# A change to a kernel

A Trainium2 kernel in raw Bass. Each change is traced through the code before it is run; then its result is given, and at the end why.

## The inputs

From the reference program:

~~~python
kernel_name = 'mk_macaron_d1_jaxref_r8_70c780'
~~~

The reference program's inputs, by name, type and shape:

~~~text
L0_attn_x: float32 [4, 1024, 128]
L0_attn_Wq: float32 [128, 128]
L0_attn_bq: float32 [128]
L0_attn_Wk: float32 [128, 128]
L0_attn_bk: float32 [128]
L0_attn_Wv: float32 [128, 128]
L0_attn_bv: float32 [128]
L0_attn_Wp: float32 [128, 128]
L0_attn_bp: float32 [128]
L0_ffn_wqkv: float32 [2, 128, 1536]
L0_ffn_q_scale: float32 [2, 64]
L0_ffn_k_scale: float32 [2, 64]
L0_ffn_wo: float32 [2, 512, 128]
L0_ffn_ln_g: float32 [2, 128]
L0_ffn_ln_b: float32 [2, 128]
L0_ffn_w1: float32 [2, 128, 682]
L0_ffn_b1: float32 [2, 682]
L0_ffn_w2: float32 [2, 341, 128]
L0_ffn_b2: float32 [2, 128]
~~~

## The kernel

This version passes the check below. Parts that the changes do not touch are left out, as marked.

~~~python
from contextlib import ExitStack
import numpy as np
import concourse.bass as bass
from concourse import mybir
FP32 = mybir.dt.float32
BF16 = mybir.dt.bfloat16
ALU = mybir.AluOpType
ACT = mybir.ActivationFunctionType
AX = mybir.AxisListType
P = 128
B, T, C = 4, 1024, 128
NT = T // P
LAYERS = 2
FH, FD, WIN = 8, 64, 64
PAIRS = FH // 2
INNER = FH * FD
# ... lines 17 to 34 left out
def rotary_tables():
    half = np.arange(0, FD, 2, dtype=np.float32)
# ... lines 37 to 83 left out
class LayerNorm:
# ... lines 85 to 125 left out
    def vector(self, dve):
        nc, m, N = self.nc, self.m, B * T // 512
        for n in range(N):
            dve.wait_ge(self.rstd_ready, n + 1)
            nc.vector.tensor_tensor(self.dst(n), m.bank[n % 4][:, :], self.rstd[:, n % 2, :], ALU.mult).then_inc(self.normed, 1)
# ... lines 131 to 144 left out
def setup_phase(nc, m, a, dst, binary, small_in, aw_in):
    ctx = ExitStack()
    with ctx:
        def sb(name, shape, dt=FP32):
            return ctx.enter_context(nc.sbuf_tensor(name, shape, dt))
        def sem(name):
            return semaphore(nc, m, ctx, name)
# ... lines 152 to 158 left out
        zeroed = sem("su_zeroed")
        x_in = sem("su_x_in")
        c_in = sem("su_c_in")
        w_in = sem("su_w_in")
        qkv_in = sem("su_qkv_in")
        t_in = sem("su_t_in")
        binary_out = sem("su_binary_out")
        summed, signs, scaled, turned, weights = (sem(f"su_{s}") for s in ("summed", "signs", "scaled", "turned", "weights"))
# ... lines 167 to 169 left out
        ready = sem("su_ready")
        x_tr = sem("su_x_tr")
        x_ev = sem("su_x_ev")
        bias_mm = sem("su_bias_mm")
        bias_done = sem("su_bias_done")
        tables = sem("su_tables")
# ... lines 176 to 181 left out
        def _(sp):
# ... lines 183 to 186 left out
            sp.wait_ge(zeroed, 1)
# ... lines 188 to 203 left out
        def _(pool):
# ... lines 205 to 208 left out
            nc.gpsimd.memset(m.mean_ones[:, :], 1.0 / C).then_inc(zeroed, 1)
            for i, name in enumerate(("Wq", "Wk", "Wv", "Wp")):
                pool.dma_start(w[:, i, :], a["L0_attn_" + name]).then_inc(aw_in, 16)
            pool.wait_ge(zeroed, 1)
# ... lines 213 to 220 left out
        def _(act):
            for q, name in enumerate(("L0_ffn_q_scale", "L0_ffn_k_scale")):
                rows = a[name].rearrange("(a l) d -> a l d", a=1)
                act.dma_start(scales[:, 0, :, q, :], rows.broadcast_to([P, LAYERS, FD])).then_inc(t_in, 16)
                for h in range(2):
                    o = 32 * h
                    act.dma_start(scales[:, 1, :, q, 32 - o:64 - o],
                                  rows[:, :, o:o + 32].broadcast_to([P, LAYERS, 32])).then_inc(t_in, 16)
            act.dma_start(base[:, :, :, :, :], a["rot"].rearrange("a p t q d -> p a t q d")).then_inc(t_in, 16)
# ... lines 230 to 233 left out
        def _(dve):
# ... lines 235 to 239 left out
            for n in range(B * NT // 4):
                dve.wait_ge(x_tr, n + 1)
                nc.vector.tensor_copy(m.X[:, n * 512:(n + 1) * 512], m.bank[n % 4][:, :]).then_inc(x_ev, 1)
# ... lines 243 to 256 left out
            for l in range(LAYERS):
                for k in range(2):
                    nc.vector.tensor_tensor(
                        m.tab[:, (l * 2 + k) * NT:(l * 2 + k + 1) * NT, :], base[:, k, :, :, :].rearrange("p t q d -> p t (q d)"),
                        scales[:, k, l, :, :].rearrange("p q d -> p (q d)").unsqueeze(1).broadcast_to([P, NT, 2 * FD]),
                        ALU.mult)
            dve.wait_ge(bias_mm, 1)
            dve.wait_ge(small_in, 16 * small_total)
            nc.vector.tensor_tensor(m.b1_all[:, :, :], m.bank[7][0:HC, 0:LAYERS * 2 * CH].rearrange("p (l k) -> p l k", l=LAYERS),
                                    b1_raw[:, :, :], ALU.add)
            for l in range(LAYERS):
                last = nc.vector.tensor_scalar(m.w_all[:, l, 512:512 + 2 * CH * HC], m.w_all[:, l, 512:512 + 2 * CH * HC],
                                               ln_g[:, l:l + 1], None, ALU.mult)
            last.then_inc(tables, 1)
        @block.tensor
        def _(pe):
            pe.wait_ge(ready, 1)
            for n in range(B * NT // 4):
# ... lines 275 to 278 left out
                for i in range(4):
                    last = nc.tensor.transpose(m.bank[n % 4][:, i * P:(i + 1) * P], x_rows[:, 4 * n + i, :], m.ident[:, :])
                last.then_inc(x_tr, 1)
            pe.wait_ge(x_ev, B * NT // 4)
            pe.wait_ge(zeroed, 1)
            norm.tensor(pe)
            pe.wait_ge(scaled, 1)
            for i in range(4):
                last = nc.tensor.transpose(m.bank[6][:, i * P:(i + 1) * P], w[:, i, :], m.ident[:, :])
# ... lines 288 to 296 left out
def ffn_phase(nc, m, name):
    ctx = ExitStack()
    with ctx:
        def sb(n, shape, dt=FP32):
            return ctx.enter_context(nc.sbuf_tensor(f"{name}_{n}", shape, dt))
        def sem(n):
            return semaphore(nc, m, ctx, f"{name}_{n}")
        hT = sb("hT", [P, B, P])
        rot = [sb(f"rot{b}", [P, 2 * INNER]) for b in range(B)]
        rot2 = [sb(f"rot2{i}", [P, 2 * INNER]) for i in range(2)]
        sq = [sb(f"sq{i}", [P, 2 * INNER]) for i in range(2)]
        ss = sb("ss", [P, B, 2 * FH])
        ssc = sb("ssc", [P, B, 2 * FH])
        log_ss = sb("log_ss", [P, B, 2 * FH])
        rnorm = sb("rnorm", [P, B, 2 * FH])
# ... lines 312 to 321 stand in the diff
        hn = sb("hn", [P, B * P])
        u = sb("u", [HC, CH, B * P])
        zeroed, x1_zero, x1_before, sums_seen = (sem(s) for s in ("zeroed", "x1_zero", "x1_before", "sums_seen"))
        ht_staged = [sem(f"ht_staged{i}") for i in range(2)]
        kprev_done, vprev_done, vmix_done = ([sem(f"{s}{b}") for b in range(B)]
# ... lines 327 to 338 stand in the diff
         lv_ready, rstd_ready, hn_ready, w2_ready, out_done) = [sem(s) for s in per_it]
        a_ready, g_ready, gelu_done, u_ready = sem("a_ready"), sem("g_ready"), sem("gelu_done"), sem("u_ready")
        block = ctx.enter_context(nc.Block())
        qk_pair = m.psum[:, 0:2, :]
        def pair(b):
            return m.psum[:, 2 + 2 * (b % 2):4 + 2 * (b % 2), :]
        V_BANK = A_BANK = m.bank[6]
# ... lines 346 to 348 left out
        class Tile:
            def __init__(self, l, t, it):
                self.l, self.t, self.it = l, t, it
                self.later = (t + NT - 1) // NT
            def cur(self, b):
                return self.it * B + (B + b + 1)
            def prev(self, b):
                return self.it * B + (b + 1)
            def now(self):
                return self.it + 2
            def before(self):
                return self.it + 1
            def chunk(self, k):
                return self.it * CH + (k + 1)
            def copied(self, copies=1):
                return self.it * (16 * copies) + 16 * copies
        def tile(it):
            return Tile(it // NT, it % NT, it)
        def turns(engine, turn, before_layer=None):
            turn(None, None, tile(0))
            turn(tile(0), None, tile(1))
            for l in range(LAYERS):
                last = l == LAYERS - 1
                if before_layer is not None:
                    before_layer(l)
                with engine.Fori(0, NT - 2 if last else NT) as t:
                    def ahead(k):
                        it = t + (l * NT + k)
                        return Tile(l, t + k, it) if last else Tile(it // NT, it % NT, it)
                    turn(ahead(1), Tile(l, t, t + l * NT), ahead(2))
            turn(tile(LAYERS * NT - 1), tile(LAYERS * NT - 2), None)
# ... lines 380 to 386 stand in the diff
            def project_qk(n, b):
                pe.wait_ge(ht_staged[b // 2], n.copied(2))
                pe.wait_ge(rot_done, n.cur(b) - 1)
                pe.wait_ge(sq_ready, n.cur(b) - 1)
                for i in range(2):
                    last = nc.tensor.matmul(qk_pair[:, i, :], hT[:, b, :],
                                            m.wqkv[:, bass.ds(n.l, 1), i * INNER:(i + 1) * INNER].rearrange("p a n -> p (a n)"),
                                            start=True, stop=True)
                last.then_inc(qk_ready, 1)
            def project_v(n, b):
                pe.wait_ge(v_evicted, n.cur(b) - 1)
                nc.tensor.matmul(V_BANK[:, :], hT[:, b, :],
                                 m.wqkv[:, bass.ds(n.l, 1), 2 * INNER:3 * INNER].rearrange("p a n -> p (a n)"),
                                 start=True, stop=True).then_inc(v_ready, 1)
            def turn_qk(n, b):
                pe.wait_ge(k_ready, n.cur(b))
                pe.wait_ge(ot_evicted, n.cur(b) - 2)
                for i in range(8):
                    last = nc.tensor.transpose(pair(b)[:, i // 4, (i % 4) * P:(i % 4 + 1) * P],
                                               rot[b][:, i * P:(i + 1) * P], m.ident[:, :])
                last.then_inc(tr_ready, 1)
            def scores(n, b):
                pe.wait_ge(qk_evicted, n.cur(b))
                for h2 in range(2):
                    nc.tensor.matmul(pair(b)[:, h2, :].rearrange("p (j n) -> p j n", j=PAIRS), m.ident_b[:, :],
                                     m.mask[:, bass.ds(n.later, 1), :].broadcast_to([P, PAIRS, P]),
                                     start=True, stop=False, skip_group_check=True)
                for j in range(PAIRS):
                    for h2 in range(2):
                        for w in range(2):
                            half = slice(FD * h2, FD * h2 + FD)
                            last = nc.tensor.matmul(
                                pair(b)[WIN * w:WIN * (w + 1), h2, j * P:(j + 1) * P],
                                qkT[b][half, 0, j, WIN * (w + 1):WIN * (w + 2)],
                                qkT[b][half, 1, j, WIN * w:WIN * (w + 2)],
# ... lines 422 to 428 stand in the diff
                last.then_inc(pt_ready, 1)
            def outputs(n, b):
                pe.wait_ge(pt_evicted, n.cur(b))
                pe.wait_ge(v_evicted, n.cur(b))
# ... lines 433 to 449 stand in the diff
                for k in range(4):
                    last = nc.tensor.matmul(G_BANK[:, :], m.w_all[:, f.l, k * P:(k + 1) * P],
                                            oT[:, k, :, :].rearrange("p b t -> p (b t)"), start=k == 0, stop=k == 3)
                last.then_inc(wo_ready, 1)
            def centre(f):
                pe.wait_ge(h2_staged, f.now())
                nc.tensor.matmul(G_BANK[:, :], m.centre[:, :], h2[:, :, :].rearrange("p b t -> p (b t)"),
                                 start=True, stop=True).then_inc(cen_ready, 1)
            def variance(f, n):
                if n:
                    pe.wait_ge(v_evicted, n.cur(B - 1))
                pe.wait_ge(csq_ready, f.now())
                nc.tensor.matmul(A_BANK[:, :], m.mean_ones[:, :], hn[:, :], start=True, stop=True).then_inc(var_ready, 1)
            def gated(f, k, alone=False):
                a_bank, g_bank = ag_banks(k, alone)
                if k == 0:
                    pe.wait_ge(hn_ready, f.now())
                elif not alone:
                    pe.wait_ge(u_ready, f.chunk(k - 1))
                nc.tensor.matmul(a_bank[0:HC, :], m.w_all[:, f.l, 512 + k * HC:512 + (k + 1) * HC],
                                 hn[:, :], start=True, stop=True).then_inc(a_ready, 1)
                nc.tensor.matmul(g_bank[0:HC, :], m.w_all[:, f.l, 512 + (CH + k) * HC:512 + (CH + k + 1) * HC],
                                 hn[:, :], start=True, stop=True).then_inc(g_ready, 1)
# ... lines 473 to 476 left out
                    last = nc.tensor.matmul(G_BANK[:, :], m.w_all[0:HC, f.l, 512 + 2 * CH * HC + k * P:512 + 2 * CH * HC + (k + 1) * P],
                                            u[:, k, :], start=k == 0, stop=k == CH - 1)
                last.then_inc(w2_ready, 1)
            def turn(n, f, x):
# ... lines 481 to 512 stand in the diff
                    gated(f, 0, n is None)
                if x:
# ... lines 515 to 530 stand in the diff
                if f:
# ... lines 532 to 547 stand in the diff
            for s in (sq_ready, v_evicted, rn_log, rn_ready, qk_evicted, p_ready, pt_evicted, ot_evicted):
                act.sem_inc(s, B)
            for s in (csq_ready, lv_ready, rstd_ready, h2_staged):
                act.sem_inc(s, 1)
            for b in range(B):
                act.sem_inc(vmix_done[b], 16)
            def squares(n, b):
                act.wait_ge(qk_ready, n.cur(b))
# ... lines 556 to 568 stand in the diff
                nc.scalar.activation(log_ss[:, b, :], ssc[:, b, :], ACT.Ln).then_inc(rn_log, 1)
                act.wait_ge(rn_log, n.cur(b))
                act.wait_ge(k_ready, n.prev(b))
                nc.scalar.activation(rnorm[:, b, :], log_ss[:, b, :], ACT.Exp, scale=-0.5).then_inc(rn_ready, 1)
            def evict_qk(n, b):
                if isinstance(n.it, int):
                    act.wait_ge(zeroed, 1)
                act.wait_ge(tr_ready, n.cur(b))
                act.wait_ge(s_ready, n.prev(b))
                act.wait_ge(kprev_done[b], n.copied())
                nc.scalar.activation(qkT[b][:, :, :, WIN:3 * WIN], pair(b).rearrange("p q (j i) -> p q j i", j=PAIRS),
                                     ACT.Copy).then_inc(qk_evicted, 1)
            def exponentials(n, b):
                act.wait_ge(shift_ready, n.cur(b))
                nc.scalar.activation(rot[b][:, :], rot[b][:, :], ACT.Exp).then_inc(p_ready, 1)
            def evict_probs(n, b):
                act.wait_ge(pt_ready, n.cur(b))
                act.wait_ge(pv_ready, n.cur(b) - 2)
# ... lines 587 to 593 stand in the diff
            def shift_tokens(f):
                act.wait_ge(x1_done, f.now())
                act.wait_ge(cen_ready, f.before())
                nc.scalar.activation(h2[0:64, :, :], x1[0:64, :, 1:P + 1], ACT.Copy)
                nc.scalar.activation(h2[64:128, :, :], x1[64:128, :, 0:P], ACT.Copy).then_inc(h2_staged, 1)
            def square_centred(f):
                act.wait_ge(cen_ready, f.now())
                nc.scalar.activation(hn[:, :], G_BANK[:, :], ACT.Square).then_inc(csq_ready, 1)
            def deviation(f):
                act.wait_ge(var_ready, f.now())
                nc.scalar.activation(hn[:, :], A_BANK[:, :], ACT.Ln, bias=m.eps[:, :]).then_inc(lv_ready, 1)
                act.wait_ge(lv_ready, f.now())
                nc.scalar.activation(hn[:, :], hn[:, :], ACT.Exp, scale=-0.5).then_inc(rstd_ready, 1)
            def gelu(f, k, alone=False):
                act.wait_ge(g_ready, f.chunk(k))
                nc.scalar.activation(u[:, k, :], ag_banks(k, alone)[1][0:HC, :], ACT.Gelu,
                                     bias=m.b1_all[:, f.l, CH + k:CH + k + 1]).then_inc(gelu_done, 1)
# ... lines 611 to 661 stand in the diff
                    values(x, 1)
                if n:
                    evict_probs(n, 3)
# ... lines 665 to 678 stand in the diff
            nc.vector.memset(x1[:, :, :], 0.0).then_inc(x1_zero, 1)
            dve.sem_inc(out_done, NT)
            def before_layer(l):
                dve.wait_ge(out_done, l * NT + NT)
# ... lines 683 to 685 left out
            def rotate(n, b):
                qk = qk_pair.rearrange("p q (h d) -> p q h d", h=FH)
                dve.wait_ge(sq_ready, n.cur(b))
                dve.wait_ge(pt_ready, n.prev(b))
                one = m.tab[:, bass.ds(n.l * (2 * NT) + n.t, 1), :].rearrange("p a (q d) -> p (a q) d", q=2).unsqueeze(2).broadcast_to([P, 2, FH, FD])
                nc.vector.tensor_tensor(rot[b][:, :].rearrange("p (q h d) -> p q h d", q=2, h=FH), qk, one, ALU.mult)
                dve.wait_ge(add_done, n.cur(b) - 2)
                two = m.tab[:, bass.ds(n.l * (2 * NT) + n.t + NT, 1), :].rearrange("p a (q d) -> p (a q) d", q=2).unsqueeze(2).broadcast_to([P, 2, FH, FD])
                dst = rot2[b % 2][:, :].rearrange("p (q h d) -> p q h d", q=2, h=FH)
                for i in range(2):
                    last = nc.vector.tensor_tensor(dst[:, :, :, 32 * i:32 * i + 32], qk[:, :, :, 32 - 32 * i:64 - 32 * i],
                                                   two[:, :, :, 32 * i:32 * i + 32], ALU.mult)
                last.then_inc(rot_done, 1)
            def sums(n, b):
                dve.wait_ge(ssc_ready, n.prev(b))
                nc.vector.tensor_reduce(ss[:, b, :], sq[b % 2][:, :].rearrange("p (h d) -> p h d", d=FD),
                                        AX.X, ALU.add).then_inc(ss_ready, 1)
            def maximum(n, b):
                dve.wait_ge(s_ready, n.cur(b))
                nc.vector.tensor_reduce(neg_max[:, b, :].rearrange("p (j a) -> p a j", a=2),
                                        pair(b).rearrange("p a (j n) -> p a j n", j=PAIRS),
                                        AX.X, ALU.max, negate=True).then_inc(max_ready, 1)
                dve.wait_ge(max_ready, n.cur(b))
                nc.vector.tensor_tensor(rot[b][:, :].rearrange("p (j a n) -> p a j n", j=PAIRS, a=2),
# ... lines 710 to 724 stand in the diff
                dve.wait_ge(out_done, f.it + NT)
                dve.wait_ge(h2_staged, f.before())
                nc.vector.tensor_copy(x1[:, :, 0:1], x1[:, :, P:P + 1]).then_inc(x1_before, 1)
                dve.wait_ge(x1_before, f.it + 1)
                dve.wait_ge(wo_ready, f.now())
                nc.vector.tensor_tensor(x1[:, :, 1:P + 1], G_BANK[:, :].rearrange("p (b t) -> p b t", b=B),
                                        x_in, ALU.add).then_inc(x1_done, 1)
            def scale_centred(f):
                dve.wait_ge(rstd_ready, f.now())
                nc.vector.tensor_tensor(hn[:, :], G_BANK[:, :], hn[:, :], ALU.mult).then_inc(hn_ready, 1)
            def gate(f, k, alone=False):
                dve.wait_ge(a_ready, f.chunk(k))
                dve.wait_ge(gelu_done, f.chunk(k))
                nc.vector.scalar_tensor_tensor(u[:, k, :], ag_banks(k, alone)[0][0:HC, :], m.b1_all[:, f.l, k:k + 1], u[:, k, :],
                                               ALU.add, ALU.mult).then_inc(u_ready, 1)
            def add_gated(f):
# ... lines 741 to 743 left out
                nc.vector.scalar_tensor_tensor(x_out, G_BANK[:, :].rearrange("p (b t) -> p b t", b=B), m.b2_all[:, f.l:f.l + 1],
                                               x1[:, :, 1:P + 1], ALU.add, ALU.add).then_inc(out_done, 1)
                if f.l == LAYERS - 1:
                    x = m.X[:, :].rearrange("p (b t) -> p b t", b=B)[:, :, bass.ds(f.t * P, P)]
                    dve.wait_ge(x1_zero, 1)
                    dve.wait_ge(out_done, f.it + NT + 1)
# ... lines 750 to 770 stand in the diff
                    rotate(x, 1)
                if f:
                    gate(f, 1, n is None)
# ... lines 774 to 804 stand in the diff
            def clip(n, b):
                pool.wait_ge(ss_ready, n.cur(b))
                pool.wait_ge(rn_log, n.prev(b))
                pool.sem_inc(sums_seen, 1)
                nc.gpsimd.tensor_scalar(ssc[:, b, :], ss[:, b, :], 1e-24, None, ALU.max).then_inc(ssc_ready, 1)
            def normalise(n, b):
                pool.wait_ge(rn_ready, n.cur(b))
                pool.wait_ge(add_done, n.cur(b))
# ... lines 813 to 832 stand in the diff
                    clip(x, 2)
            turns(pool, turn)
        @block.sync
        def _(sp):
            def stage(n, pair_of_rows):
# ... lines 838 to 844 stand in the diff
                for half in range(2):
                    rows = slice(64 * half, 64 * half + 64)
                    sp.dma_start(hT[rows, two, :], m.xs[rows, bass.ds(n.l, 1), two, bass.ds(n.t * P + (1 - half), P)]
# ... lines 848 to 854 stand in the diff
                sp.wait_ge(pv_ready, n.prev(b))
                sp.dma_start(v_mix[b][0:64, :, :], v_cur[b][64:128, :, :]).then_inc(vprev_done[b], 16)
            def mix(n, b):
                sp.wait_ge(v_evicted, n.cur(b))
                sp.dma_start(v_mix[b][64:128, :, :], v_cur[b][0:64, :, :]).then_inc(vmix_done[b], 16)
# ... lines 860 to 880 left out
def load_stacks(sp, scratch, Q, K, b, j, done):
    def quad(which):
        if isinstance(b, int):
# ... lines 884 to 887 left out
    sp.dma_start(Q[0:KROWS, :, :].rearrange("p h t -> p (h t)"),
                 quad(0).unsqueeze(0).broadcast_to([PARTS, PARTS * DH, 4 * T])).then_inc(done, 16)
    for i in range(PARTS):
        rows = slice(i * PARTS * DH, (i + 1) * PARTS * DH)
        sp.dma_start(K[rows, :, :].rearrange("p h t -> p (h t)"),
                     quad(1)[i * DH:(i + 1) * DH].unsqueeze(0).broadcast_to([PARTS, DH, 4 * T])).then_inc(done, 16)
def load_max_stacks(sp, scratch, Qm, Km, b, j, done):
    def head(which, h):
        v = scratch[which, b:b + 1] if isinstance(b, int) else scratch[which, bass.ds(b, 1)]
        at = slice(4 * j + h, 4 * j + h + 1) if isinstance(b, int) else bass.ds(j * 4 + h, 1)
        return v[:, 0:2, :, at, :].rearrange("a i d h t -> (a i d) (h t)")
    for h in range(4):
        group = slice(32 * h, 32 * h + 32)
        sp.dma_start(Qm[group, :], head(0, h).unsqueeze(0).broadcast_to([2, 2 * DH, T])).then_inc(done, 16)
        for i in range(2):
            half = slice(32 * h + 16 * i, 32 * h + 16 * i + 16)
            sp.dma_start(Km[half, :], head(1, h)[i * DH:(i + 1) * DH].unsqueeze(0).broadcast_to([2, DH, T])).then_inc(done, 16)
def project_phase(nc, m, a, stream, V, Y, Q, K, Qm, Km, scratch, binary):
    N = B * T // 512
    ctx = ExitStack()
    with ctx:
        def sb(n, shape, dt=FP32):
            return ctx.enter_context(nc.sbuf_tensor(f"prj_{n}", shape, dt))
        def sem(n):
            return semaphore(nc, m, ctx, f"prj_{n}")
# ... lines 913 to 920 left out
        loaded = sem("loaded")
        centred, squared, varred, logged, rstd_ready, normed = (
            sem(s) for s in ("centred", "squared", "varred", "logged", "rstd_ready", "normed"))
        qk_ready, part1, rest_ready, part2, part3, v_ready, v_done = (
            sem(s) for s in ("qk_ready", "part1", "rest_ready", "part2", "part3", "v_ready", "v_done"))
        stored = [[sem(f"stored{b}{i}") for i in range(2)] for b in range(B)]
        third_stored = [[sem(f"third_stored{b}{i}") for i in range(2)] for b in range(B)]
        stacks, zeroed = sem("stacks"), sem("zeroed")
# ... lines 929 to 934 left out
        def _(pe):
            for n in range(N + 2):
# ... lines 937 to 950 left out
                if n >= 2:
                    k = n - 2
                    pe.wait_ge(normed, k + 1)
                    for u in (2 * k, 2 * k + 1):
                        if u >= 3:
                            pe.wait_ge(rest_ready, u - 2)
                        nc.tensor.matmul(qk_bank[u % 3][:, :], m.att_w[:, u % 2, :], stream(k),
                                         start=True, stop=True).then_inc(qk_ready, 1)
# ... lines 959 to 963 left out
                    last.then_inc(v_ready, 1)
        @block.scalar
        def _(act):
            nc.scalar.preload_act_table_set("natural_log_exp_and_others")
            for n in range(N + 2):
# ... lines 969 to 985 left out
                if n >= 2:
                    for u in (2 * n - 4, 2 * n - 3):
                        act.wait_ge(qk_ready, u + 1)
# ... lines 989 to 994 left out
        def _(dve):
            nc.vector.memset(K[1][64:ROWS, :, :].rearrange("p h t -> p (h t)").bitcast(FP32), ONES_BF16)
            for n in range(1, N + 2):
                if n <= N:
                    k = n - 1
                    dve.wait_ge(rstd_ready, k + 1)
                    nc.vector.tensor_tensor(stream(k), cen_bank[k % 2][:, :], rstd[:, k % 2, :], ALU.mult).then_inc(normed, 1)
                if n == 2:
                    dve.wait_ge(loaded, 16 * 5)
                if n >= 2:
                    k = n - 2
                    for u in (2 * k, 2 * k + 1):
# ... lines 1007 to 1009 left out
                        nc.vector.scalar_tensor_tensor(rest[:, u % 2, :], qk_bank[u % 3][:, :], m.att_bias[:, u % 2:u % 2 + 1],
                                                       part(u, 0), ALU.add, ALU.subtract).then_inc(rest_ready, 1)
                        dve.wait_ge(rest_ready, u + 1)
                        nc.vector.tensor_copy(part(u, 1), rest[:, u % 2, :]).then_inc(part2, 1)
                    dve.wait_ge(v_ready, k + 1)
                    nc.vector.tensor_tensor(V[:, 4 * k:4 * k + 4, :], v_bank[:, :].rearrange("p (i o) -> p i o", i=4),
                                            m.bv_row[:, :].unsqueeze(1).broadcast_to([P, 4, C]), ALU.add).then_inc(v_done, 1)
        @block.gpsimd
        def _(pool):
            for tile, value in ((Q[0], 0.0), (K[0], ONES_BF16), (Q[1], 0.0), (Q[2], 0.0), (K[2], ONES_BF16)):
                nc.gpsimd.memset(tile[64:ROWS, :, :].rearrange("p h t -> p (h t)").bitcast(FP32), value).then_inc(zeroed, 1)
            pool.wait_ge(zeroed, 5)
# ... lines 1022 to 1028 left out
        def _(sp):
# ... lines 1030 to 1032 left out
            sp.dma_start(m.bv_row[:, :], a["L0_attn_bv"].rearrange("(a n) -> a n", a=1).broadcast_to([P, C])).then_inc(loaded, 16)
# ... lines 1034 to 1048 left out
def attention_phase(nc, m, a, V, Y, Q, K, Qm, Km, scratch):
    ctx = ExitStack()
    with ctx:
        def sb(n, shape, dt=FP32):
            return ctx.enter_context(nc.sbuf_tensor(f"att_{n}", shape, dt))
        def sem(n):
            return semaphore(nc, m, ctx, f"att_{n}")
# ... lines 1056 to 1062 left out
        rden = sb("rden", [P, 2, 4, 4])
        (set_up, ring_filled, ring_freed, combined, slot_free, rows_in, e_filled, e_done, av_done,
         o_evicted, rd_ready, v_staged) = (sem(s) for s in (
             "set_up", "ring_filled", "ring_freed", "combined", "slot_free", "rows_in", "e_filled",
             "e_done", "av_done", "o_evicted", "rd_ready", "v_staged"))
        stack_in, max_in = ([sem(f"{name}{s}") for s in range(SLOTS)] for name in ("stack_in", "max_in"))
# ... lines 1069 to 1091 left out
        class Quad:
# ... lines 1093 to 1112 left out
            def half(self, qc, ahead=0):
# ... lines 1114 to 1123 left out
        def _(pe):
            def fill(use, q, bank, freed):
# ... lines 1126 to 1139 left out
                else:
                    _, ahead, qc = use
                    pe.wait_ge(o_evicted, q.half(qc, ahead) + 1)
# ... lines 1143 to 1149 left out
            def scores(q, u, e):
                qc, kt = u // NT, u % NT
                pe.wait_ge(e_done, q.pairs(u, e))
                for h in (2 * e, 2 * e + 1):
                    last = nc.tensor.matmul(e_slot(e)[:, h % 2, :], K[q.slot()][:, h, kt * P:(kt + 1) * P],
                                            Q[q.slot()][:, h, qc * 512:(qc + 1) * 512], start=True, stop=True)
                last.then_inc(e_filled, 1)
            def products(q, u, ahead=0):
                qc, kt = u // NT, u % NT
                if kt == 0:
                    pe.wait_ge(o_evicted, q.half(qc, ahead))
# ... lines 1161 to 1187 left out
        def _(act):
            def evict(q, qc, ahead=0):
                act.wait_ge(av_done, q.step(NT * qc + NT - 1 + ahead * STEPS) + 2)
                act.wait_ge(rd_ready, q.half(qc, ahead))
# ... lines 1192 to 1208 left out
            act.sem_inc(rd_ready, 2)
# ... lines 1210 to 1212 left out
        def _(dve):
            def drain(use, q, bank, filled):
# ... lines 1215 to 1222 left out
                else:
                    _, ahead, qc = use
                    out = bank[:, :].rearrange("p (i g r) -> p i g r", i=4, g=4)
                    nc.vector.reciprocal(rden[:, qc, :, :], out[:, :, :, DH]).then_inc(rd_ready, 1)
                    dve.wait_ge(rd_ready, q.half(qc, ahead) + 2)
# ... lines 1228 to 1294 left out
def output_phase(nc, m, Y):
    N = B * T // 512
    ctx = ExitStack()
    with ctx:
        def sem(n):
            return semaphore(nc, m, ctx, f"outp_{n}")
        yT = ctx.enter_context(nc.sbuf_tensor("outp_yT", [P, 2, 512], FP32))
        turned, evicted, projected, added = (sem(s) for s in ("turned", "evicted", "projected", "added"))
# ... lines 1303 to 1327 left out
        def _(dve):
            for n in range(N):
                x = m.X[:, n * 512:(n + 1) * 512]
                dve.wait_ge(projected, n + 1)
                nc.vector.scalar_tensor_tensor(x, m.bank[2 + n % 2][:, :], m.att_bias[:, 2:3], x,
                                               ALU.add, ALU.add).then_inc(added, 1)
# ... lines 1334 to 1365 left out
        def sb(name, shape, dt=FP32):
            return ctx.enter_context(nc.sbuf_tensor(name, shape, dt))
# ... lines 1368 to 1370 left out
        m.X = sb("X", [P, B * T])
# ... lines 1372 to 1377 left out
        m.ident = sb("ident", [P, P])
        m.centre = sb("centre", [P, P])
# ... lines 1380 to 1429 left out
~~~

## The check

Each version is built for the chip and then run in the instruction-level simulator with its race detector on. The run must end, and the outputs must be finite and agree with the reference within bounds. A version can fail by a data race, a semaphore race, a deadlock, NaN or inf, wrong values, a read of memory that it has not written, or a refusal by the build. The simulator fills memory that was never written with NaN and refuses most reads of bytes that still belong to an earlier tile. The race detector takes semaphore waits and drains, with what follows from them, as order. Queue order serves between TensorE's matmuls and transposes, except in the row-tile case below; on another engine it does not order a compute instruction's write after an earlier compute instruction's read, whatever the distance. It also counts as data races, when nothing orders them, two engines on one PSUM bank and 32-partition quadrant, reads included; two matmuls from different row tiles of one tiling mode into one bank and quadrant; and two Pool instructions in which different Q7 cores both read or both write the same 16 partitions, the cores being counted from each operand's start partition. A wait on an engine's compute instruction covers its earlier compute instructions. Most reads of SBUF or PSUM bytes last written under another tensor's name are refused, padding included.

## Change 1, to the kernel above

~~~diff
--- before.py
+++ after.py
@@ -312,10 +312,10 @@
         qkT = [sb(f"qkT{b}", [P, 2, PAIRS, 3 * WIN]) for b in range(B)]
         neg_max = sb("neg_max", [P, B, FH])
         probsT = [sb(f"probsT{i}", [P, FH, P]) for i in range(2)]
-        v_cur = [sb(f"v_cur{b}", [P, FH, FD + 1]) for b in range(B)]
-        v_mix = [sb(f"v_mix{b}", [P, FH, FD + 1]) for b in range(B)]
+        v_cur = [sb(f"v_cur{b}", [P, FH, FD]) for b in range(B)]
+        v_mix = [sb(f"v_mix{b}", [P, FH, FD]) for b in range(B)]
         rden = sb("rden", [P, B, FH])
-        o = [sb(f"o{i}", [P, INNER]) for i in range(2)]
+        den = sb("den", [P, B, FH])
         oT = sb("oT", [P, 4, B, P])
         x1 = sb("x1", [P, B, P + 1])
         h2 = sb("h2", [P, B, P])
@@ -327,12 +327,12 @@
                                              for s in ("kprev_done", "vprev_done", "vmix_done"))
         per_b = ("qk_ready", "v_ready", "sq_ready", "ss_ready", "ssc_ready", "rn_log", "rn_ready",
                  "rot_done", "add_done", "k_ready", "tr_ready", "qk_evicted", "v_evicted", "s_ready",
-                 "max_ready", "shift_ready", "p_ready", "pt_ready", "pt_evicted", "pv_ready", "rd_ready",
-                 "o_ready", "ot_ready", "ot_evicted")
+                 "max_ready", "shift_ready", "p_ready", "den_ready", "rd_ready", "pn_ready", "pt_ready",
+                 "pt_evicted", "pv_ready", "ot_evicted")
         (qk_ready, v_ready, sq_ready, ss_ready, ssc_ready, rn_log, rn_ready,
          rot_done, add_done, k_ready, tr_ready, qk_evicted, v_evicted, s_ready,
-         max_ready, shift_ready, p_ready, pt_ready, pt_evicted, pv_ready, rd_ready,
-         o_ready, ot_ready, ot_evicted) = [sem(s) for s in per_b]
+         max_ready, shift_ready, p_ready, den_ready, rd_ready, pn_ready, pt_ready,
+         pt_evicted, pv_ready, ot_evicted) = [sem(s) for s in per_b]
         per_it = ("wo_ready", "x1_done", "h2_staged", "cen_ready", "csq_ready", "var_ready",
                   "lv_ready", "rstd_ready", "hn_ready", "w2_ready", "out_done")
         (wo_ready, x1_done, h2_staged, cen_ready, csq_ready, var_ready,
@@ -380,7 +380,7 @@
             turn(None, tile(LAYERS * NT - 1), None)
         @block.tensor
         def _(pe):
-            for s in (qk_ready, v_ready, tr_ready, s_ready, pt_ready, pv_ready, ot_ready):
+            for s in (qk_ready, v_ready, tr_ready, s_ready, pt_ready, pv_ready):
                 pe.sem_inc(s, B)
             for s in (wo_ready, cen_ready, var_ready, w2_ready):
                 pe.sem_inc(s, 1)
@@ -422,7 +422,7 @@
                                 start=False, stop=True, skip_group_check=True)
                 last.then_inc(s_ready, 1)
             def turn_probs(n, b):
-                pe.wait_ge(p_ready, n.cur(b))
+                pe.wait_ge(pn_ready, n.cur(b))
                 for h in range(FH):
                     last = nc.tensor.transpose(pair(b)[:, h // 4, (h % 4) * P:(h % 4 + 1) * P],
                                                rot[b][:, h * P:(h + 1) * P], m.ident[:, :])
@@ -433,17 +433,14 @@
                 pe.wait_ge(vmix_done[b], n.copied() + 16)
                 pe.wait_ge(vprev_done[b], n.copied())
                 for h in range(FH):
+                    half = slice(FD * (h % 2), FD * (h % 2) + FD)
                     for w in range(2):
+                        o = (h // 2) * P + WIN * w
                         last = nc.tensor.matmul(
-                            pair(b)[WIN * w:WIN * (w + 1), h // 4, (h % 4) * (FD + 1):(h % 4 + 1) * (FD + 1)],
-                            probsT[b % 2][:, h, WIN * w:WIN * (w + 1)], (v_cur if w else v_mix)[b][:, h, :],
+                            pair(b)[half, 0, o:o + WIN],
+                            (v_cur if w else v_mix)[b][:, h, :], probsT[b % 2][:, h, WIN * w:WIN * (w + 1)],
                             start=True, stop=True)
                 last.then_inc(pv_ready, 1)
-            def turn_outputs(n, b):
-                pe.wait_ge(o_ready, n.cur(b))
-                for i in range(4):
-                    last = nc.tensor.transpose(pair(b)[:, 0, i * P:(i + 1) * P], o[b % 2][:, i * P:(i + 1) * P], m.ident[:, :])
-                last.then_inc(ot_ready, 1)
             def project_out(f):
                 pe.wait_ge(ot_evicted, f.cur(B - 1))
                 pe.wait_ge(out_done, f.it + NT)
@@ -481,32 +478,31 @@
                 if n:
                     project_qk(n, 3)
                     turn_qk(n, 1)
+                if f:
+                    project_out(f)
+                if n:
+                    scores(n, 1)
                     turn_probs(n, 0)
-                if f:
-                    project_out(f)
-                if n:
-                    scores(n, 1)
+                    project_v(n, 3)
+                if f:
+                    centre(f)
+                if n:
                     outputs(n, 0)
-                    project_v(n, 3)
-                    turn_outputs(n, 0)
-                if f:
-                    centre(f)
                 if x:
                     project_qk(x, 0)
                 if n:
                     turn_qk(n, 2)
+                if f:
+                    variance(f, n)
+                if n:
+                    scores(n, 2)
                     turn_probs(n, 1)
-                if f:
-                    variance(f, n)
-                if n:
-                    scores(n, 2)
-                    outputs(n, 1)
                 if x:
                     if f:
                         pe.wait_ge(lv_ready, f.now())
                     project_v(x, 0)
                 if n:
-                    turn_outputs(n, 1)
+                    outputs(n, 1)
                 if f:
                     if x:
                         pe.wait_ge(v_evicted, x.cur(0))
@@ -515,16 +511,15 @@
                     project_qk(x, 1)
                 if n:
                     turn_qk(n, 3)
+                if f:
+                    gated(f, 1, n is None)
+                if n:
+                    scores(n, 3)
                     turn_probs(n, 2)
                 if f:
-                    gated(f, 1, n is None)
-                if n:
-                    scores(n, 3)
+                    gated(f, 2, n is None)
+                if n:
                     outputs(n, 2)
-                if f:
-                    gated(f, 2, n is None)
-                if n:
-                    turn_outputs(n, 2)
                 if x:
                     project_qk(x, 2)
                     turn_qk(x, 0)
@@ -532,16 +527,13 @@
                     project_down(f, n is None)
                 if x:
                     project_v(x, 1)
+                    scores(x, 0)
                 if n:
                     turn_probs(n, 3)
                 if x:
-                    scores(x, 0)
+                    project_v(x, 2)
                 if n:
                     outputs(n, 3)
-                if x:
-                    project_v(x, 2)
-                if n:
-                    turn_outputs(n, 3)
             turns(pe, turn)
         @block.scalar
         def _(act):
@@ -556,13 +548,11 @@
                 act.wait_ge(ss_ready, n.cur(b) - 2)
                 nc.scalar.activation(sq[b % 2][:, :], qk_pair, ACT.Square).then_inc(sq_ready, 1)
             def values(n, b):
-                if isinstance(n.it, int):
-                    act.wait_ge(zeroed, 2)
                 act.wait_ge(v_ready, n.cur(b))
                 act.wait_ge(pv_ready, n.prev(b))
                 act.wait_ge(vprev_done[b], n.copied())
                 act.wait_ge(vmix_done[b], n.copied())
-                nc.scalar.activation(v_cur[b][:, :, 0:FD], V_BANK[:, :].rearrange("p (h d) -> p h d", h=FH),
+                nc.scalar.activation(v_cur[b][:, :, :].rearrange("p h d -> p (h d)"), V_BANK[:, :],
                                      ACT.Copy).then_inc(v_evicted, 1)
             def norms(n, b):
                 act.wait_ge(ssc_ready, n.cur(b))
@@ -587,7 +577,7 @@
                 nc.scalar.activation(probsT[b % 2][:, :, :].rearrange("p h t -> p (h t)"),
                                      pair(b).rearrange("p a n -> p (a n)"), ACT.Copy).then_inc(pt_evicted, 1)
             def evict_outputs(n, b):
-                act.wait_ge(ot_ready, n.cur(b))
+                act.wait_ge(pv_ready, n.cur(b))
                 act.wait_ge(wo_ready, n.before())
                 nc.scalar.activation(oT[:, :, b, :], pair(b)[:, 0, :].rearrange("p (k t) -> p k t", k=4),
                                      ACT.Copy).then_inc(ot_evicted, 1)
@@ -611,51 +601,56 @@
             def turn(n, f, x):
                 if not n:
                     nc.scalar.preload_act_table_set("natural_log_exp_and_others")
+                if f:
+                    evict_outputs(f, 3)
                 if n:
                     squares(n, 3)
                     evict_qk(n, 1)
+                if f:
+                    shift_tokens(f)
+                if n:
                     evict_probs(n, 0)
-                if f:
-                    shift_tokens(f)
-                if n:
                     norms(n, 3)
                     values(n, 3)
+                if f:
+                    square_centred(f)
+                if n:
+                    exponentials(n, 1)
                     evict_outputs(n, 0)
-                if f:
-                    square_centred(f)
-                if n:
-                    exponentials(n, 1)
                 if x:
                     squares(x, 0)
                 if n:
                     evict_qk(n, 2)
+                if f:
+                    deviation(f)
+                if n:
                     evict_probs(n, 1)
-                if f:
-                    deviation(f)
                 if x:
                     values(x, 0)
                     norms(x, 0)
                 if n:
+                    exponentials(n, 2)
                     evict_outputs(n, 1)
-                    exponentials(n, 2)
                 if f:
                     gelu(f, 0, n is None)
                 if x:
                     squares(x, 1)
                 if n:
                     evict_qk(n, 3)
+                if f:
+                    gelu(f, 1, n is None)
+                if n:
                     evict_probs(n, 2)
                 if f:
-                    gelu(f, 1, n is None)
                     gelu(f, 2, n is None)
-                if n:
-                    evict_outputs(n, 2)
                 if f and n:
                     nc.scalar.preload_act_table_set("natural_log_exp_and_others")
                 if n:
                     exponentials(n, 3)
                 if x:
                     norms(x, 1)
+                if n:
+                    evict_outputs(n, 2)
                 if x:
                     squares(x, 2)
                     evict_qk(x, 0)
@@ -665,14 +660,11 @@
                 if x:
                     norms(x, 2)
                     values(x, 2)
-                if n:
-                    evict_outputs(n, 3)
-                if x:
                     exponentials(x, 0)
             turns(act, turn)
         @block.vector
         def _(dve):
-            for s in (ss_ready, rot_done, max_ready, shift_ready, rd_ready, o_ready):
+            for s in (ss_ready, rot_done, max_ready, shift_ready, den_ready, rd_ready):
                 dve.sem_inc(s, B)
             for s in (x1_done, hn_ready):
                 dve.sem_inc(s, 1)
@@ -710,15 +702,13 @@
                                         pair(b).rearrange("p a (j n) -> p a j n", j=PAIRS),
                                         neg_max[:, b, :].rearrange("p (j a) -> p a j", a=2).unsqueeze(3).broadcast_to([P, 2, PAIRS, P]),
                                         ALU.add).then_inc(shift_ready, 1)
-            def divide(n, b):
-                dve.wait_ge(pv_ready, n.cur(b))
-                out = pair(b)[:, :, 0:4 * (FD + 1)].rearrange("p a (h d) -> p a h d", h=4)
-                nc.vector.reciprocal(rden[:, b, :].rearrange("p (a h) -> p a h", a=2), out[:, :, :, FD]).then_inc(rd_ready, 1)
-                dve.wait_ge(rd_ready, n.cur(b))
-                dve.wait_ge(ot_ready, n.cur(b) - 2)
-                nc.vector.tensor_tensor(o[b % 2][:, :].rearrange("p (a h d) -> p a h d", a=2, h=4), out[:, :, :, 0:FD],
-                                        rden[:, b, :].rearrange("p (a h) -> p a h", a=2).unsqueeze(3).broadcast_to([P, 2, 4, FD]),
-                                        ALU.mult).then_inc(o_ready, 1)
+            def denominators(n, b):
+                dve.wait_ge(p_ready, n.cur(b))
+                nc.vector.tensor_reduce(den[:, b, :], rot[b][:, :].rearrange("p (h n) -> p h n", h=FH),
+                                        AX.X, ALU.add).then_inc(den_ready, 1)
+                dve.wait_ge(den_ready, n.cur(b))
+                dve.wait_ge(pn_ready, n.prev(b))
+                nc.vector.reciprocal(rden[:, b, :], den[:, b, :]).then_inc(rd_ready, 1)
             def add_attention(f):
                 x_in = m.xs[:, f.l, :, bass.ds(f.t * P + 1, P)]
                 dve.wait_ge(x1_zero, 1)
@@ -750,21 +740,24 @@
                     nc.vector.scalar_tensor_tensor(x, x_out, 0.5, x, ALU.mult, ALU.add)
             def turn(n, f, x):
                 if n:
+                    denominators(n, 0)
                     rotate(n, 3)
                     sums(n, 3)
                 if f:
                     add_attention(f)
                 if n:
-                    divide(n, 0)
                     maximum(n, 1)
+                if n:
+                    denominators(n, 1)
                 if x:
                     rotate(x, 0)
                     sums(x, 0)
                 if f:
                     scale_centred(f)
                 if n:
-                    divide(n, 1)
                     maximum(n, 2)
+                if n:
+                    denominators(n, 2)
                 if f:
                     gate(f, 0, n is None)
                 if x:
@@ -774,31 +767,27 @@
                 if x:
                     sums(x, 1)
                 if n:
-                    divide(n, 2)
                     maximum(n, 3)
                 if f:
                     gate(f, 2, n is None)
+                if n:
+                    denominators(n, 3)
                 if x:
                     rotate(x, 2)
                     sums(x, 2)
                 if f:
                     add_gated(f)
-                if n:
-                    divide(n, 3)
                 if x:
                     maximum(x, 0)
             turns(dve, turn, before_layer)
         @block.gpsimd
         def _(pool):
-            for s in (add_done, ssc_ready, k_ready):
+            for s in (add_done, ssc_ready, k_ready, pn_ready):
                 pool.sem_inc(s, B)
             for b in range(B):
                 last = nc.gpsimd.memset(qkT[b][:, 1, :, 2 * WIN:3 * WIN], 0.0)
             last.then_inc(zeroed, 1)
-            for b in range(B):
-                last = nc.gpsimd.memset(v_cur[b][:, :, :], 1.0)
-            last.then_inc(zeroed, 1)
-            pool.wait_ge(zeroed, 2)
+            pool.wait_ge(zeroed, 1)
             def add(n, b):
                 pool.wait_ge(rot_done, n.cur(b))
                 nc.gpsimd.tensor_tensor(rot[b][:, :], rot[b][:, :], rot2[b % 2][:, :], ALU.add).then_inc(add_done, 1)
@@ -813,20 +802,31 @@
                 qk = rot[b][:, :].rearrange("p (h d) -> p h d", d=FD)
                 nc.gpsimd.tensor_tensor(qk, qk, rnorm[:, b, :].unsqueeze(2).broadcast_to([P, 2 * FH, FD]),
                                         ALU.mult).then_inc(k_ready, 1)
+            def normalise_probs(n, b):
+                pool.wait_ge(rd_ready, n.cur(b))
+                p = rot[b][:, :].rearrange("p (h n) -> p h n", h=FH)
+                nc.gpsimd.tensor_tensor(p, p, rden[:, b, :].unsqueeze(2).broadcast_to([P, FH, P]),
+                                        ALU.mult).then_inc(pn_ready, 1)
             def turn(n, f, x):
                 if n:
+                    normalise_probs(n, 0)
                     normalise(n, 2)
                     add(n, 3)
                     clip(n, 3)
                 if n:
+                    normalise_probs(n, 1)
                     normalise(n, 3)
                 if x:
                     add(x, 0)
                     clip(x, 0)
+                if n:
+                    normalise_probs(n, 2)
                 if x:
                     normalise(x, 0)
                     add(x, 1)
                     clip(x, 1)
+                if n:
+                    normalise_probs(n, 3)
                 if x:
                     normalise(x, 1)
                     add(x, 2)
@@ -838,7 +838,7 @@
                 if not isinstance(n.it, int):
                     if pair_of_rows == 0:
                         sp.lower_val(n.it + 1)
-                    sp.wait_ge(zeroed, 2)
+                    sp.wait_ge(zeroed, 1)
                 two = slice(2 * pair_of_rows, 2 * pair_of_rows + 2)
                 sp.wait_ge(v_ready, n.prev(2 * pair_of_rows + 1))
                 sp.wait_ge(out_done, n.it + 1)
@@ -848,7 +848,7 @@
                                  .rearrange("p a b t -> p (a b) t")).then_inc(ht_staged[pair_of_rows], 16)
             def keep_keys(n, b):
                 if isinstance(n.it, int):
-                    sp.wait_ge(zeroed, 2)
+                    sp.wait_ge(zeroed, 1)
                 sp.wait_ge(s_ready, n.prev(b))
                 sp.dma_start(qkT[b][:, 1, :, 0:WIN], qkT[b][:, 1, :, 2 * WIN:3 * WIN]).then_inc(kprev_done[b], 16)
             def keep_values(n, b):
~~~

### Trace

1. Hunks in order.
- `v_cur`, `v_mix` shrink from `[P, FH, FD + 1]` to `[P, FH, FD]`; `o` goes, `den` `[P, B, FH]` comes.
- Semaphores: `o_ready`, `ot_ready` go; `den_ready`, `pn_ready` come. The PE's initial increments drop `ot_ready`.
- `turn_probs` waits on `pn_ready`.
- `outputs` swaps operands and writes `pair(b)[half, 0, o:o + WIN]`. `turn_outputs` is removed.
- PE order in `turn` is rearranged.
- `values` loses its `zeroed` wait and writes all of `v_cur[b]`. `evict_outputs` waits on `pv_ready`.
- Act order: `evict_outputs(f, 3)` moves to the start of the next turn.
- DVE: `divide` becomes `denominators`; initial increments are adjusted.
- Pool: the `v_cur` memset to 1.0 is removed, `pool.wait_ge(zeroed, 1)` replaces 2, and `normalise_probs` is added.
- SP: `zeroed` waits go from 2 to 1 in `stage` and `keep_keys`.

2. Is the new `outputs` shape legal? The stationary operand is `v[:, h, :]`, 128 x 64. The moving operand is `probsT[..., WIN*w:WIN*(w+1)]`, 128 x 64. The output is 64 x 64. For h=0 it occupies partitions 0-63 and for h=1 partitions 64-127, both legal column tile starts. K is 128 in all of them, so there is no second row tile. For h=7, w=1: o = 3*128+64 = 448, ending at 512, the bank's last column.

3. Does the result land as `project_out` expects? Inner index h*64+d maps to k = h//2 and partition (h%2)*64+d, which is `oT[:, k, b, :]` against `m.w_all[:, f.l, k * P:...]`. Token 64w+i is column o+i. The layout agrees. Every matmul has `start=True` and nothing accumulates, so cleared written-bits do no harm.

4. Normalisation: `rot[b]` holds 8 heads x 128 keys, shifted as `(j a n)` with h = 2j+a. `den` sums n over 128 per (row, h), and the row is the query. `normalise_probs` multiplies row-wise by `rden`, then the transpose follows. This equals the former division. Pool touches SBUF only.

5. Is `rot[b]` ordered? Act's Exp increments `p_ready`; DVE waits on it and reduces. `den_ready` is waited on before the reciprocal, so `rd_ready` covers the reduce. Pool waits on `rd_ready` and writes; PE waits on `pn_ready`; the next `rotate` waits on `pt_ready` at `n.prev(b)`. The DVE's next write of `den` follows that same chain, and `rden` has the `pn_ready` wait at `n.prev(b)`. Initial counts of 4 match `cur(b)` = it*4+b+5: at it=0, b=0 the wait is 5.

6. Are the PSUM pairs ordered? `turn_qk(n, b)` waits for `ot_evicted` at `cur(b) - 2`. For b=1 that is head group 3 of the preceding tile, which act evicts first in its turn. For `turn_qk(x, 0)` it is `evict_outputs(n, 2)`, placed ahead of `evict_qk(x, 0)` on act. The pair's bank 1 was last read by `evict_probs`, before `pt_evicted`, which the outputs waited on.

7. Could the new order deadlock? In a middle turn `denominators(n, 1)` needs `exponentials(n, 1)`, which needs `maximum(n, 1)`, already behind it on the DVE. Act's preceding work needs `clip(n, 3)`, `project_v(n, 3)` and `centre(f)`. Those need `rotate(n, 3)`, `sums(n, 3)`, `add_attention(f)` and `shift_tokens(f)`, all earlier in their queues. `rotate(x, 0)` then needs `turn_probs(n, 0)`, which needs `normalise_probs(n, 0)`, first on Pool. `project_out(f)` waits for `ot_evicted` of f's b=3, first on act. `denominators(n, 3)` needs `exponentials(n, 3)`, behind `gelu(f, 2)`; its bank comes from `gated(f, 2)`, whose `u_ready` wait is met by `gate(f, 1)`, earlier on the DVE. No cycle is found.

8. Who now writes `v_cur` before its first read? The removed memset wrote all of `v_cur[b][:, :, :]`, not only the ones column. `keep_values(n, b)` does `sp.dma_start(v_mix[b][0:64, :, :], v_cur[b][64:128, :, :])`. At it=0, b=0 its wait is `pv_ready` >= 1, already met by the initial 4.

9. Can `values(tile 0)` come before that copy? It waits for `vprev_done[b]` at `n.copied()` = 16. The printed initial increments raise `vmix_done[b]` by 16 but not `vprev_done[b]`, and the only printed incrementer of that semaphore is `keep_values`. So the copy for tile 0 precedes the first write of `v_cur[b]`. The SP turn body is left out, but its lines are untouched.

10. Could the missing lines skip the copy at tile 0? `outputs(tile 0)` reads all 128 partitions of `v_mix[b]` for w=0. `mix` writes only 64-127; rows 0-63 are written by `keep_values` alone in the printed code, and Pool's block holds no memset of `v_mix`. But with the copy skipped, `values` and `outputs` at tile 0 would never get past their waits for `vprev_done[b]` at 16, unless a left-out line raises it: a deadlock, not a pass.

11. Does masking save it? The first window's weights on absent keys are zero, but the contraction still multiplies the value rows: 0 * NaN is NaN. Before the change those rows held 1.0. By contrast, the analogous keys are still protected by the memset of `qkT[b][:, 1, :, 2 * WIN:3 * WIN]` and `zeroed` at 1.

12. How would it show? The bytes of `v_cur[b][64:128]` are either never written, or last written under a setup tensor's name, since setup's context has closed. Both are reads of memory this tensor never wrote. A finite-value report at the copy or the matmul is the alternative form; left-out sizes keep the address open.

13. Weighing: the layout, normalisation, PSUM order and queue order hold. The one fault is certain on every schedule and is met in the first tile: `keep_values` copies `v_cur` before anything writes it. The forecast is a refused or unwritten read, with NaN as the nearest alternative.

Verdict before the run: it reads memory that it has not written, or goes out of bounds (chance of passing: 4 in 100).

### Result

The version read memory that it had not written, or went out of bounds.

~~~text
RuntimeError: Attempt to read data for sbuf tensor f0_v_cur0 (id: 53) accessed memory that's uninitialized
~~~

## Trying a fix

Steps 8 and 9 of the trace found this fault. `f0_v_cur0` in the message is `v_cur[0]` of the first feed-forward phase, read by `keep_values` at tile 0. The repair has to supply initialised rows and a `zeroed` count of 2 that is waited on before `v_cur` is copied or overwritten; all four `v_cur[b]` need it.

~~~diff
--- before.py
+++ after.py
@@ -549,4 +549,6 @@
                 nc.scalar.activation(sq[b % 2][:, :], qk_pair, ACT.Square).then_inc(sq_ready, 1)
             def values(n, b):
+                if isinstance(n.it, int):
+                    act.wait_ge(zeroed, 2)
                 act.wait_ge(v_ready, n.cur(b))
                 act.wait_ge(pv_ready, n.prev(b))
@@ -788,5 +790,8 @@
                 last = nc.gpsimd.memset(qkT[b][:, 1, :, 2 * WIN:3 * WIN], 0.0)
             last.then_inc(zeroed, 1)
-            pool.wait_ge(zeroed, 1)
+            for b in range(B):
+                last = nc.gpsimd.memset(v_cur[b][:, :, :], 0.0)
+            last.then_inc(zeroed, 1)
+            pool.wait_ge(zeroed, 2)
             def add(n, b):
                 pool.wait_ge(rot_done, n.cur(b))
@@ -839,5 +844,5 @@
                     if pair_of_rows == 0:
                         sp.lower_val(n.it + 1)
-                    sp.wait_ge(zeroed, 1)
+                    sp.wait_ge(zeroed, 2)
                 two = slice(2 * pair_of_rows, 2 * pair_of_rows + 2)
                 sp.wait_ge(v_ready, n.prev(2 * pair_of_rows + 1))
@@ -849,5 +854,5 @@
             def keep_keys(n, b):
                 if isinstance(n.it, int):
-                    sp.wait_ge(zeroed, 1)
+                    sp.wait_ge(zeroed, 2)
                 sp.wait_ge(s_ready, n.prev(b))
                 sp.dma_start(qkT[b][:, 1, :, 0:WIN], qkT[b][:, 1, :, 2 * WIN:3 * WIN]).then_inc(kprev_done[b], 16)
~~~

The memsets give every copied row a finite zero, and masked weights of zero leave the result unchanged. The second `zeroed` increment and the waits for 2 restore the ordering that the passing kernel had, provided that `keep_keys` precedes `keep_values` in the left-out SP turn, which is likely. No new semaphore or space is needed. The remaining risk is a race or a deadlock in the rearranged queues that the early stop hid; recounting the printed waits finds none. Chance of passing: 84 in 100.

The patched version passed the check.

The patch cures the fault and keeps the whole rearrangement, giving up only the dropped memset and its waits, with 0.0 in place of 1.0. The count of 2 is not needed as such, though the section above says that the repair has to supply it: one increment on the last `v_cur` memset, waited for at 1, would cover the earlier Pool memsets too. The pass supports that an SP wait for the memsets stands ahead of `keep_values` in the left-out turn, likely the one in `keep_keys`. That `f0` is the first phase, and that the masked weights are exactly zero, rest on lines that are left out. The wait in `values` is probably implied by `vprev_done[b]`; no run tested it alone. The patched version was not run on a chip.

## Why change 1 failed

A buffer must be written before a DMA first copies from it, as here; the check refuses most reads of unwritten memory, this one included. Before the change the Pool memset to 1.0 filled all of `v_cur`, value rows included, and its second increment of `zeroed` was waited on in SP's `stage` and `keep_keys`. `keep_values` has no such wait of its own, so its order rests on an SP wait ahead of it, likely the one in `keep_keys`.

A chip would be exposed too: SBUF would hold leftover bytes, and `outputs` contracts rows 0-63 of `v_mix` against masked probabilities. If those weights are exactly zero, any finite leftover drops out, but a NaN or inf pattern poisons the sum. Whether such a pattern lies there was not tested.

The trace in hindsight. The forecast was right. Steps 8 and 9 decided it. Step 6 misnames one thing: in "head group 3 of the preceding tile" the 3 is the batch index `b`, not a head group; the wait it describes is right. Its sentence on bank 1 holds, since the new `outputs` writes only bank 0 of the pair. The result settles the doubt of step 12 over how the fault shows: an uninitialized read, not NaN. The SP turn body was left out, so steps 8 and 9 rested on `keep_values` running for tile 0; step 10 covered the case in which it does not. The patched version's pass supports the layout, normalisation and queue order of steps 2 to 7 in the simulator only.

To carry over. When a change removes a memset because one column of a buffer is no longer needed, check every other part that the memset filled, above all rows that a carry-over copy reads in the first iteration before the producer has run.
